# A change to a kernel

A Trainium2 kernel in Tile. Each change is traced through the code before it is run; then its result is given, and at the end why.

## The inputs

From the reference program:

~~~python
kernel_name = 'mk_sandwich_d1_jaxref_r8_52352d'
_drawn_inputs = setup_inputs
def setup_inputs(seed: int=0):
    np.random.seed(seed)
    _w = jnp.asarray
    def _L0_attn_setup():
        import jax, jax.numpy as jnp
        import numpy as np
        import math
        B, T, E = (2, 256, 256)
        G, QPG, D = (4, 4, 128)
        def sinusoidal_pe(t, d, dtype):
            pos = jnp.arange(t, dtype=jnp.float32)[:, None]
            i = jnp.arange(0, d, 2, dtype=jnp.float32)
            inv_freq = jnp.exp(-(jnp.log(10000.0) * i / d))
            ang = pos * inv_freq
            pe = jnp.zeros((t, d), dtype=jnp.float32)
            pe = pe.at[:, 0::2].set(jnp.sin(ang)).at[:, 1::2].set(jnp.cos(ang))
            return pe.astype(dtype)
        key = jax.random.key(seed)
        ks = jax.random.split(key, 6)
        s = lambda fan_in: 1.0 / math.sqrt(fan_in)
        return {'x': jax.random.normal(ks[0], (B, T, E), dtype=jnp.float32), 'wq': jax.random.uniform(ks[1], (E, G * QPG * D), jnp.float32, -s(E), s(E)), 'bq': jax.random.uniform(ks[2], (G * QPG * D,), jnp.float32, -s(E), s(E)), 'wkv': jax.random.uniform(ks[3], (E, 2 * G * D), jnp.float32, -s(E), s(E)), 'bkv': jax.random.uniform(ks[4], (2 * G * D,), jnp.float32, -s(E), s(E)), 'wo': jax.random.uniform(ks[5], (G * QPG * D, E), jnp.float32, -s(G * QPG * D), s(G * QPG * D))}
    _L0_attn_in = _L0_attn_setup()
    def _L0_ffn_setup():
        import jax, jax.numpy as jnp
        import numpy as np
        H = 256
        F = 176
        E = 64
        TOP_K = 6
        CAP = 64
        SCALE = 1.0
        F_SH = 2 * F
        B, S = (1, 256)
        key = jax.random.key(seed)
        ks = jax.random.split(key, 8)
        s = 0.02
        return {'hidden_states': jax.random.normal(ks[0], (B, S, H), jnp.float32), 'gate_w': jax.random.normal(ks[1], (E, H), jnp.float32) * s, 'w_gate': jax.random.normal(ks[2], (E, H, F), jnp.float32) * s, 'w_up': jax.random.normal(ks[3], (E, H, F), jnp.float32) * s, 'w_down': jax.random.normal(ks[4], (E, F, H), jnp.float32) * s, 'sh_gate': jax.random.normal(ks[5], (F_SH, H), jnp.float32) * s, 'sh_up': jax.random.normal(ks[6], (F_SH, H), jnp.float32) * s, 'sh_down': jax.random.normal(ks[7], (H, F_SH), jnp.float32) * s}
    _L0_ffn_in = _L0_ffn_setup()
    _d = {'L0_attn_x': _L0_attn_in['x'], 'L0_attn_wq': _L0_attn_in['wq'], 'L0_attn_bq': _L0_attn_in['bq'], 'L0_attn_wkv': _L0_attn_in['wkv'], 'L0_attn_bkv': _L0_attn_in['bkv'], 'L0_attn_wo': _L0_attn_in['wo'], 'L0_ffn_gate_w': _L0_ffn_in['gate_w'], 'L0_ffn_w_gate': _L0_ffn_in['w_gate'], 'L0_ffn_w_up': _L0_ffn_in['w_up'], 'L0_ffn_w_down': _L0_ffn_in['w_down'], 'L0_ffn_sh_gate': _L0_ffn_in['sh_gate'], 'L0_ffn_sh_up': _L0_ffn_in['sh_up'], 'L0_ffn_sh_down': _L0_ffn_in['sh_down']}
    _x0 = _d['L0_attn_x']
    _d['L0_attn_x'] = jax.random.normal(jax.random.fold_in(jax.random.key(seed), 1), (8, 512, 256), dtype=_x0.dtype)
    del _x0
    return _d
def setup_inputs(seed=0):
    import zlib
    import numpy as np
    out = dict(_drawn_inputs(seed))
    spreads = {}
    factors = {'L0_attn_bq': 2.822,
     'L0_ffn_gate_w': 3.506,
     'L0_ffn_w_gate': 2.861,
     'L0_ffn_w_up': 2.748,
     'L0_ffn_w_down': 2.758}
    for name, (base, spread) in spreads.items():
        noise = np.random.default_rng([zlib.crc32(name.encode()), seed]).standard_normal(out[name].shape)
        drawn = base * np.exp(spread * noise) if base else spread * noise
        out[name] = jnp.asarray(drawn.astype(out[name].dtype))
    for name, factor in factors.items():
        out[name] = (out[name] * factor).astype(out[name].dtype)
    return out
~~~

## The kernel

This version passes the check below. Parts that the changes do not touch are left out, as marked.

~~~python
import itertools
import math
from contextlib import ExitStack
import concourse.bass as bass
import concourse.tile as tile
from concourse import mybir
from concourse._compat import with_exitstack
from concourse.bass import ds, ts
from concourse.masks import make_identity
F32 = mybir.dt.float32
U32 = mybir.dt.uint32
I32 = mybir.dt.int32
# ... lines 13 to 16 left out
P = 128
B, T, E = 8, 512, 256
NT = B * T
NI = T // P
BS = 32
AT = [0, 4, 7, 9]
NB = AT[-1] + 1
NC = E // P
G, QPG, D = 4, 4, 128
NH = G * QPG
NX, F, TOPK, CAP = 64, 176, 6, 64
FC = F // 2
NM = NX // 2
FSH = 2 * F
SH_CHUNKS = [(0, 128), (128, 128), (256, 96)]
EPS = 1e-5
NEG = -3.0e38
BIG = 3.0e38
ROW = E + NX
WARM = 14
# ... lines 37 to 42 stand in the diff
    nc = tc.nc
    PSUM = bass.MemoryType.PSUM
    const = ctx.enter_context(tc.tile_pool(name="const", bufs=1))
# ... lines 46 to 52 stand in the diff
    x1_d = dram.tile([NT, E], F32, tag="x1_d", name="x1_d")
    xg_d = dram.tile([ET_ROWS + 1, ROW], F32, tag="xg_d", name="xg_d")
# ... lines 55 to 60 stand in the diff
    nc.gpsimd.memset(mhalf, -0.5)
    mhalf_abs = const.tile([P, NI], F32, tag="mhalf_abs", name="mhalf_abs")
    nc.gpsimd.memset(mhalf_abs, 0.5)
    def norm_scales(tiles, name):
        n = len(tiles)
        st = small.tile([P, n, 6], F32, tag="st", name=f"st_{name}")
# ... lines 67 to 86 left out
    def rows_of(d, first):
        return d[first : first + T, :].rearrange("(i p) e -> p i e", p=P)
# ... lines 89 to 94 left out
    def transpose_rows(dst, rows, name):
        for c in range(NC):
            pt = ps_s.tile([P, T], F32, tag="s", name=f"pt_{name}_{c}")
            for i in range(NI):
                nc.tensor.transpose(pt[:, ts(i, P)], rows[:, i, ts(c, P)], ident)
            (on_act, on_dve)[c](dst[:, c, :], pt)
    readings = []
    def exchange_rows(dst, rows, blocks, ex):
        for i in range(NI):
            nc.vector.transpose(blocks[:, :, :, i, :].rearrange("p k c t -> p c k t"),
                                rows[:, i, :E].rearrange("p (c k t) -> p c k t", c=NC, t=BS))
        for a in range(NI):
            nc.sync.dma_start(out=ex[:, a, :].rearrange("(k s) f -> s k f", s=BS),
                              in_=blocks[ts(a, BS)].rearrange("s k c i t -> s k (c i t)"))
        readings.append(lambda: nc.sync.dma_start(out=dst().rearrange("p a c i t -> p (a c i t)"),
                                                  in_=ex.rearrange("p a f -> p (a f)")))
    def in_order(xt, c):
        return xt[:, c, :] if len(xt.shape) == 3 else xt[:, :, c, :, :].rearrange("p a i t -> p i a t")
    def as_taken(out, xt):
        return out if len(xt.shape) == 3 else out.rearrange("p (i a t) -> p i a t", i=NI, a=NI)
    with ExitStack() as part:
        def pool(name, bufs):
            return part.enter_context(tc.tile_pool(name=name, bufs=bufs))
        wpool = pool("weights", 1)
        p1 = pool("p1", 1)
        p2 = pool("p2", 2)
        p3 = pool("p3", 2)
        ET = mybir.EngineType
        order = ExitStack()
        order.enter_context(tc.manual_schedule(engines={ET.PE, ET.DVE, ET.Activation, ET.Pool, ET.SP}))
# ... lines 125 to 128 left out
        def load_x(b):
            t = p2.tile([P, NI, E], F32, tag="x", name=f"x_{b}")
            rows = x[ts(b, T), :].rearrange("(i p) e -> p i e", p=P)
# ... lines 132 to 145 left out
        bq_sb = load(bq_t, [D, NH], "bq_sb")
        pe_sb = load(pe_t, [D, T], "pe_sb")
        bv_sb = load(bv.partition_broadcast(P), [P, G * D], "bv_sb")
        wq_sb = [load(wq[:, ts(g, QPG * D)].rearrange("(c p) n -> p c n", p=P), [P, NC, QPG * D], f"wq_sb{g}")
# ... lines 150 to 171 left out
        for odd in range(2):
            nc.gpsimd.memset(offs[ts(odd, CAP), :], float(NT + odd * (ET_ROWS + CAP)))
            nc.gpsimd.iota(own[ts(odd, CAP), :], pattern=[[0, 1]], base=0, channel_multiplier=1,
# ... lines 175 to 181 left out
        places = wpool.tile([P, CAP], F32, tag="places", name="places")
        nc.gpsimd.iota(places, pattern=[[1, CAP]], base=1, channel_multiplier=0,
                       allow_small_or_imprecise_dtypes=True)
        turn = wpool.tile([1, NM], F32, tag="turn", name="turn")
        nc.gpsimd.iota(turn, pattern=[[-1, NM]], base=NM, channel_multiplier=0,
                       allow_small_or_imprecise_dtypes=True)
        def zeros():
# ... lines 189 to 191 left out
            nc.sync.dma_start(out=y_d[ET_ROWS : ET_ROWS + CAP, :], in_=zero[:CAP, :E])
            yield
            for r in range(ET_ROWS + CAP, 2 * (ET_ROWS + CAP), P):
                n = min(P, 2 * (ET_ROWS + CAP) - r)
                nc.sync.dma_start(out=y_d[r : r + n, :], in_=zero[:n, :E])
                yield
        NK = B * NH
        seqs = {}
        live = {}
        po = {}
        def prepare(b):
            s = seqs[b] = {"kt": []}
            def rows():
# ... lines 205 to 207 left out
            def normal():
                mv, rs = s.pop("scales")
# ... lines 210 to 212 left out
            def turn():
                if 0 < b <= EARLY + 1:
                    blocks = p1.tile([P, NI, NC, NI, BS], F32, tag="y", name=f"xb_a{b}")
                    def rows():
                        s["rows"] = p1.tile([P, NI, NC, NI, BS], F32, tag="y", name=f"xr_a{b}")
                        return s["rows"]
                    exchange_rows(rows, s["xn"], blocks, exr_d[0])
                    return
                s["xnt"] = p2.tile([P, NC, T], F32, tag="xnt", name=f"xnt_{b}")
                transpose_rows(s["xnt"], s["xn"], f"a{b}")
            def sort():
                s["xnt"] = p2.tile([P, NC, T], F32, tag="xnt", name=f"xnt_{b}")
# ... lines 225 to 231 stand in the diff
                kt = p2.tile([D, T], F32, tag="kt", name=f"kt_{b}_{g}", bufs=5)
                nc.vector.scalar_tensor_tensor(kt, pk, bk_sb[:, g : g + 1], pe_sb, ALU.add, ALU.add)
                s["kt"].append(kt)
# ... lines 235 to 241 stand in the diff
                nc.vector.tensor_add(s["v"][:, i, :], pv, bv_sb)
            yield rows
            yield scales
            yield normal
            yield turn
            if 0 < b <= EARLY + 1:
                yield sort
            for g in range(G):
                yield lambda g=g: keys(g)
            for i in range(NI):
# ... lines 252 to 264 stand in the diff
            if i == 0:
                l["least"] = small.tile([P, NI], F32, tag="least", name=f"least_{k}")
                l["total"] = small.tile([P, NI], F32, tag="total", name=f"total_{k}")
            psc = ps_s.tile([P, T], F32, tag="s", name=f"psc_{k}_{i}")
            nc.tensor.matmul(psc[:, :w], lhsT=l["qt"][:, ts(i, P)], rhs=seqs[b]["kt"][h // QPG][:, :w],
                             start=True, stop=True)
            e = p2.tile([P, w], F32, tag=f"e{i}", name=f"e_{k}_{i}")
            nc.vector.tensor_tensor_reduce(
                out=e, in0=psc[:, :w], in1=mask[:, T - w :], scale=-1.0 / math.sqrt(D), scalar=BIG,
                op0=ALU.add, op1=ALU.min, accum_out=l["least"][:, i : i + 1])
# ... lines 275 to 277 left out
        def weigh(k):
            l = live[k]
            recip = small.tile([P, NI], F32, tag="recip", name=f"recip_{k}")
            nc.vector.reciprocal(recip, l["total"])
            engine = nc.gpsimd if k < NK - 1 else nc.vector
            for n, e in enumerate(l["e"]):
                engine.tensor_scalar(e, e, recip[:, n : n + 1], 1.0, ALU.mult, ALU.mult)
        def turned(k):
            l = live[k]
            eb = p2.tile([P, NI, NB, BS], F32, tag="eb", name=f"eb_{k}", bufs=1)
            for i in range(NI):
                for js in ([0, 1], [2, 3]):
# ... lines 290 to 294 left out
                    nc.vector.transpose(
                        blocks.rearrange("p c j t -> p j c t"),
                        l["e"][i][:, js[0] * P : (js[-1] + 1) * P].rearrange("p (j c t) -> p j c t", c=NI, t=BS))
            ex = ex_d[k % 2]
            for a in range(NI):
                nc.sync.dma_start(out=ex[:, a, :].rearrange("(c s) f -> s c f", s=BS),
                                  in_=eb[ts(a, BS)].rearrange("s c n t -> s c (n t)"))
            while readings:
                readings.pop()()
            l["et"] = p2.tile([P, NI, NB, BS], F32, tag="et", name=f"et_{k}")
            nc.sync.dma_start(out=l["et"].rearrange("s a n t -> s (a n t)"), in_=ex.rearrange("p a f -> p (a f)"))
        def turned_at_once(k, evictions=(on_act, on_dve) * 2):
            l = live[k]
            l["et"] = p2.tile([P, NI, NB, BS], F32, tag="et", name=f"et_{k}")
            for j in range(NI):
                pt = ps_s.tile([P, NI, NI, BS], F32, tag="s", name=f"pe_{k}_{j}")
                for i in range(j, NI):
                    nc.tensor.transpose(pt[:, i - j, :, :].rearrange("p a t -> p (a t)"), l["e"][i][:, ts(j, P)], ident)
                evictions[j](l["et"][:, :, AT[j] : AT[j] + NI - j, :].rearrange("p a n t -> p n a t"),
                             pt[:, : NI - j, :, :])
# ... lines 315 to 321 stand in the diff
            l["ao"] = p2.tile([D, T], F32, tag="ao", name=f"ao_{k}")
            ao, rows = l["ao"].rearrange("d (i a t) -> d i a t", i=NI, a=NI), pav.rearrange("d a i t -> d i a t")
            if k < NK - 1:
                on_act(ao, rows)
            else:
                on_dve(ao[:, :2], rows[:, :2])
                on_act(ao[:, 2:], rows[:, 2:])
        def project(k):
            b, h = divmod(k, NH)
            if h == 0:
                po[b] = [ps_o.tile([P, 2, E], F32, tag=f"o{n}", name=f"po_{b}_{n}") for n in range(2)]
            ao = live.pop(k)["ao"]
            for i in range(NI):
                nc.tensor.matmul(po[b][i // 2][:, i % 2, :], lhsT=ao[:, ts(i, P)], rhs=wo_sb[:, h, :],
                                 start=h == 0 and i % 2 == 0, stop=h == NH - 1, skip_group_check=True)
        keys = [None]
        def best(dst, src):
            for r in range(0, CAP, 8):
                nc.vector.max(dst[:, r : r + 8], src)
                if r + 8 < CAP:
                    nc.vector.match_replace(out=src, in_to_replace=dst[:, r : r + 8], in_values=src,
                                            imm_value=0.0)
# ... lines 344 to 350 stand in the diff
            nc.vector.tensor_reduce(most, pg, AX.X, ALU.max, negate=True)
            sc = p1.tile([P, NI, NX], F32, tag="sc", name=f"sc_{b}")
            total = small.tile([P, NI], F32, tag="gtotal", name=f"gtotal_{b}")
            for i in range(NI):
                nc.scalar.activation(sc[:, i, :], pg[:, i, :], AF.Exp, bias=most[:, i : i + 1],
                                     accum_out=total[:, i : i + 1])
# ... lines 357 to 360 left out
            left = p1.tile([P, NI, NX], F32, tag="sc", name=f"left_{b}")
# ... lines 362 to 365 left out
            yield
            nc.vector.memset(top[:, :, TOPK:], -1.0)
            for i in range(NI):
                nc.vector.match_replace(out=left[:, i, :], in_to_replace=top[:, i, :],
                                        in_values=xg[:, i, E:ROW], imm_value=-2.0)
            chosen = p1.tile([P, NI, NX], BF16, tag="chosen", name=f"chosen_{b}")
# ... lines 372 to 378 stand in the diff
                        nc.tensor.matmul(pp[:, i, :], lhsT=w, rhs=chosen[:, j, :], start=n == 0,
                                         stop=n == len(terms) - 1)
                base = table["base"]
                at = table["places"] = p1.tile([P, NI, NX], F32, tag="sc", name=f"places_{b}")
                nc.vector.tensor_add(at, pp[:, :NI, :], base.unsqueeze(1).to_broadcast([P, NI, NX]))
                nc.vector.tensor_mul(at, at, chosen)
                if b + 1 < B:
                    table["base"] = p1.tile([P, NX], F32, tag="base", name=f"base_{b + 1}", bufs=2)
                    nc.vector.tensor_add(table["base"], base, pp[:, NI, :])
                nc.sync.dma_start(out=rows_of(lxg_d, b * T - ET_ROWS)[:, :, :ROW], in_=xg)
                nc.sync.dma_start(out=rows_of(lxg_d, b * T - ET_ROWS)[:, :, ROW:], in_=at)
                yield
# ... lines 391 to 397 stand in the diff
            if b == 0:
                keys[0] = p2.tile([P, CAP + T // 2], F32, tag="keys", name="keys_0")
                nc.gpsimd.memset(keys[0][:, :CAP], 0.0)
            now = keys[0]
            nc.vector.scalar_tensor_tensor(now[:, CAP:], keyrow, float(-b * T), pc.rearrange("p j t -> p (j t)"),
                                           ALU.add, ALU.mult)
            keys[0] = p2.tile([P, CAP + T // 2], F32, tag="keys", name=f"keys_{b + 1}")
# ... lines 405 to 411 stand in the diff
            nc.vector.tensor_copy(both[:, CAP:], pm)
            first = p1.tile([NX, CAP], F32, tag="first", name="first")
            yield
# ... lines 415 to 421 stand in the diff
            none = p1.tile([P, NM], F32, tag="none", name="none")
            nc.vector.tensor_scalar(none, pk, 0.0, own, ALU.is_equal, ALU.mult)
            row = p1.tile([P, NM], F32, tag="row", name="row")
            nc.vector.tensor_scalar(row, pk, 0.0, float(ET_ROWS - NT), ALU.is_equal, ALU.mult)
            nc.vector.tensor_sub(row, row, pk)
            idx = p1.tile([P, NM, 2], U32, tag="idx", name="idx")
            nc.vector.tensor_scalar_add(idx[:, :, 0], row, float(NT))
            nc.vector.scalar_tensor_tensor(idx[:, :, 1], row, offs, none, ALU.add, ALU.add)
            table["idx"], table["first"] = idx, first
        def free_slots():
            first, both = table["first"], p1.tile([NX, 2 * CAP], F32, tag="both", name="taken")
            nc.vector.tensor_scalar(both[:, :CAP], first, 0.0, None, ALU.is_gt)
            taken = p1.tile([NX, 1], F32, tag="taken", name="taken_sum")
            nc.vector.tensor_reduce(taken, both[:, :CAP], AX.X, ALU.add)
            nc.vector.tensor_scalar(both[:, CAP:], ident[:NX, :NX], taken, None, ALU.mult)
            onesf = p1.tile([NX, P], F32, tag="onesf", name="onesf")
            nc.vector.memset(onesf, 1.0)
# ... lines 439 to 445 stand in the diff
            nc.vector.tensor_copy(table["base"], pf[:, 0, :])
            any_ = p1.tile([1, NM], F32, tag="any", name="any")
            nc.vector.tensor_reduce(any_, pf[0:1, 1, :].rearrange("o (m k) -> o m k", k=2), AX.X, ALU.max)
            yield
            lst = p1.tile([1, 1 + NM], F32, tag="lst", name="lst")
            nc.vector.tensor_reduce(lst[:, 0:1], any_, AX.X, ALU.add)
            nc.vector.tensor_scalar(lst[:, 0:1], lst[:, 0:1], -1.0, 0.0, ALU.add, ALU.max)
            nc.vector.tensor_mul(any_, any_, turn)
            for r in range(0, NM, 8):
                nc.vector.max(lst[:, 1 + r : 9 + r], any_)
                if r + 8 < NM:
# ... lines 457 to 459 left out
            work = table["work"] = p1.tile([1, 1 + NM], I32, tag="work", name="work")
            nc.vector.tensor_copy(work[:, 0:1], lst[:, 0:1])
            nc.vector.tensor_scalar(lst[:, 1:], lst[:, 1:], -1.0, float(NM), ALU.mult, ALU.add)
            nc.vector.tensor_scalar_min(work[:, 1:], lst[:, 1:], float(NM - 1))
        table, pairs = {}, {}
        def start_pair(m):
            l = pairs[m] = {"m": m}
            l["gx"] = p3.tile([P, ROW], F32, tag="gx", name=f"gx_{m}", bufs=3)
# ... lines 468 to 470 left out
        def load_gate_up(key):
            l, queue = pairs[key], nc.sync if key == "late" else nc.scalar
            m = l["m"]
            l["wgu"] = p3.tile([P, 2, 2, 2, F], F32, name=f"wgu_{key}", **l.get("wgu_at", {"tag": "wgu"}))
            for k, w in enumerate((w_gate, w_up)):
                queue.dma_start(out=l["wgu"][:, :, k, :, :].rearrange("p e c f -> p e (c f)"),
                                in_=w[ds(m * 2, 2)].rearrange("e (p c) f -> p e (c f)", p=P))
        def load_down(key):
            l, queue = pairs[key], nc.sync if key == "late" else nc.scalar
            m = l["m"]
            l["wd"] = p3.tile([FC, 2, 2, E], F32, name=f"wd_{key}", **l.get("wd_at", {"tag": "wd"}))
            queue.dma_start(out=l["wd"].rearrange("p e c h -> p e (c h)"),
                            in_=w_down[ds(m * 2, 2)].rearrange("e (p c) h -> p e (c h)", p=FC))
        def turn_rows(key):
            l = pairs[key]
            pt = ps_s.tile([P, 2, P], F32, tag="s", name=f"ptx_{key}")
            rows = l["gx"][:, :E].rearrange("s (p c) -> s c p", c=2)
            for c in range(2):
                nc.tensor.transpose(pt[:, c, :], rows[:, c, :], ident)
            l["gxt"] = p3.tile([P, 2, P], F32, tag="gxt", name=f"gxt_{key}")
            on_dve(l["gxt"], pt)
            l["gw"] = p3.tile([P, 2], F32, tag="gw", name=f"gw_{key}", bufs=4)
# ... lines 493 to 499 stand in the diff
                                     rhs=l["wgu"][:, e, :, c, :], start=c == 0, stop=c == 1)
            l["hid"] = p3.tile([P, F], F32, tag="xhid", name=f"hid_{key}")
            nc.scalar.activation(l["hid"], pgu[:, 0, :], AF.Tanh, scale=0.5)
            l["pgu"] = pgu
        def gate_up_hidden(key):
            l = pairs[key]
            pgu = l.pop("pgu")
            nc.vector.scalar_tensor_tensor(l["hid"], l["hid"], 1.0, pgu[:, 0, :], ALU.add, ALU.mult)
            nc.vector.scalar_tensor_tensor(l["hid"], l["hid"], 0.5, pgu[:, 1, :], ALU.mult, ALU.mult)
        def turn_hidden(key):
            l = pairs[key]
            pt = ps_s.tile([P, 2, P], F32, tag="s", name=f"pth_{key}")
            cols = l["hid"].rearrange("s (p c) -> s c p", c=2)
            for c in range(2):
                nc.tensor.transpose(pt[:FC, c, :], cols[:, c, :], ident)
            l["ht"] = p3.tile([FC, 2, P], F32, tag="ht", name=f"ht_{key}")
# ... lines 516 to 522 stand in the diff
                                     rhs=l["wd"][:, e, c, :], start=c == 0, stop=c == 1)
            dd = l["dd"] = p3.tile([P, E], F32, tag="dd", name=f"dd_{key}", bufs=3)
            if key == "late":
                on_act(dd, pd)
                return
            for e in range(2):
                rows = slice(e * CAP, (e + 1) * CAP)
                nc.scalar.mul(dd[rows, :], pd[rows, :], l["gw"][rows, e : e + 1])
        def scatter(m):
            nc.gpsimd.indirect_dma_start(
                out=y_d[:, :], out_offset=bass.IndirectOffsetOnAxis(ap=table["idx"][:, m, 1:2], axis=0),
                in_=pairs.pop(m)["dd"], in_offset=None, compute_op=ALU.add)
        def marks(m, scores, places_, name, pool, tag):
            at = small.tile([P, 2, NI, 2], F32, tag="at", name=f"at_{name}")
            for n, t in enumerate((places_, scores)):
                nc.vector.tensor_copy(at[:, n, :, :], t[:, :, ds(m * 2, 2)])
            t = pool.tile([P, 2, NI, 2, CAP], F32, tag=tag, name=f"marks_{name}")
            shape = [P, NI, 2, CAP]
            nc.vector.tensor_tensor(t[:, 0], at[:, 0].unsqueeze(3).to_broadcast(shape),
                                    places.unsqueeze(1).unsqueeze(1).to_broadcast(shape), ALU.is_equal)
            nc.vector.tensor_tensor(t[:, 1], t[:, 0], at[:, 1].unsqueeze(3).to_broadcast(shape), ALU.mult)
            return t[:, 0].rearrange("p i e c -> p i (e c)"), t[:, 1].rearrange("p i e c -> p i (e c)")
        def gather(key, parts):
            pt = ps_s.tile([P, 2, P], F32, tag="s", name=f"ptx_{key}")
            terms = [(xg[:, i, :E].rearrange("s (p c) -> s c p", c=2), mark[:, i, :])
                     for xg, mark in parts for i in range(NI)]
            for c in range(2):
                for n, (rows, mark) in enumerate(terms):
                    nc.tensor.matmul(pt[:, c, :], lhsT=rows[:, c, :], rhs=mark, start=n == 0, stop=n == len(terms) - 1)
            gxt = pairs[key]["gxt"] = p3.tile([P, 2, P], F32, tag="gxt", name=f"gxt_{key}")
            on_dve(gxt, pt)
        def turn_scores(marked, name, pool, tag, bufs=None):
            pt = ps_s.tile([P, T], F32, tag="s", name=f"pgt_{name}")
            for i in range(NI):
                nc.tensor.transpose(pt[:, ts(i, P)], marked[:, i, :], ident)
            gt = pool.tile([P, T], F32, tag=tag, name=f"gt_{name}", bufs=bufs)
            on_act(gt, pt)
            return gt
        def experts():
# ... lines 562 to 564 left out
            for m in range(NM + 5):
                if m < NM:
                    start_pair(m)
                for behind_, step in ((5, down), (3, gate_up), (4, turn_hidden), (1, load_gate_up), (3, load_down)):
                    if 0 <= m - behind_ < NM:
                        step(m - behind_)
                yield
                if 0 <= m - 3 < NM:
                    gate_up_hidden(m - 3)
                if 0 <= m - 5 < NM:
                    scatter(m - 5)
                if 0 <= m - 2 < NM:
# ... lines 577 to 579 left out
                if m == NM + 4:
# ... lines 581 to 595 left out
        def finish(b, tags):
            ys = [q.tile([P, NI, E], F32, tag=tag, name=f"y{n}_{b}") for n, (q, tag) in enumerate(tags[:2])]
            for k in range(2):
                nc.scalar.dma_start(out=ys[k], in_=rows_of(y_d, k * (ET_ROWS + CAP) + b * T))
# ... lines 600 to 611 left out
        def shared(b, xt2, l, banks="mmmmmm"):
            hid = p1.tile([P, len(SH_CHUNKS), T], F32, tag="hid", name=f"hid_{b}")
            banks, todo = iter(banks), {}
            def part(py, n):
                fw = SH_CHUNKS[n][1]
                for i in range(NI):
                    nc.tensor.matmul(py[i // 2][:, i % 2, :], lhsT=hid[:fw, n, ts(i, P)], rhs=sd_sb[:fw, n, :],
                                     start=n == 2 and i % 2 == 0, stop=False, skip_group_check=True)
            def late(py):
                l["y"] = p1.tile([P, NI, E], F32, tag="y", name=f"y_{b}")
                for i in range(NI):
                    nc.tensor.matmul(py[i // 2][:, i % 2, :], lhsT=l["gt"][:, ts(i, P)], rhs=l["dd"], start=False,
                                     stop=True, skip_group_check=True)
                    if i % 2:
                        on_act(l["y"][:, i - 1 : i + 1, :], py[i // 2])
                nc.sync.dma_start(out=rows_of(ly_d, b * T - ET_ROWS), in_=l["y"])
            l |= {"late": late, "part": part, "hidden": lambda n: todo.pop(n)()}
            for n, (f0, fw) in reversed(list(enumerate(SH_CHUNKS))):
                mw = min(P, fw + NX // 2)
# ... lines 631 to 637 stand in the diff
                    pgu.append(pp)
                if fw < P:
                    l["lg"] = p1.tile([NX, T], F32, tag="y", name=f"lg_{b}")
                    on_act(l["lg"][: NX // 2, :], pgu[0][fw:, :])
                    on_act(l["lg"][NX // 2 :, :], pgu[1][fw:, :])
                gs = (p2.tile([P, T], F32, tag="qt", name=f"gs_{b}_{n}") if b == B - 2 and n == 0 else
                      p2.tile([P, T], F32, tag="gs", name=f"gs_{b}_{n}", bufs=1))
                nc.scalar.activation(gs[:fw, :], pgu[0][:fw, :], AF.Tanh, scale=0.5)
                def hidden(n=n, fw=fw, gs=gs, pgu=pgu):
                    nc.vector.scalar_tensor_tensor(gs[:fw, :], gs[:fw, :], 1.0, pgu[0][:fw, :], ALU.add, ALU.mult)
                    nc.vector.scalar_tensor_tensor(hid[:fw, n, :], gs[:fw, :], 0.5, pgu[1][:fw, :], ALU.mult, ALU.mult)
                todo[n] = hidden
                yield
                if b != B - 2 or n == 2:
                    todo.pop(n)()
                    yield
            if b >= B - 2:
                return
            def products(i, py, first, last):
                for n, (f0, fw) in enumerate(SH_CHUNKS):
                    nc.tensor.matmul(py, lhsT=hid[:fw, n, ts(i, P)], rhs=sd_sb[:fw, n, :], start=first and n == 0,
# ... lines 659 to 665 stand in the diff
                    if b >= EARLY:
                        nc.tensor.matmul(py[:, k, :], lhsT=l["gt"][:, ts(i, P)], rhs=l["dd"], start=False, stop=True,
                                         skip_group_check=True)
                on_act(y[:, ts(n, 2), :], py)
            yield
            nc.sync.dma_start(out=rows_of(y_d, b * T) if b < EARLY else rows_of(ly_d, b * T - ET_ROWS), in_=y)
            yield
        def feed_forward(b):
            xt, sums = seqs[b]["x"], po.pop(b)
            l = {}
            def copies():
                l["o"] = p1.tile([P, NI, E], F32, tag="xn", name=f"o_{b}")
                for n in range(2):
                    nc.scalar.copy(l["o"][:, ts(n, 2), :], sums[n])
            def scales(src, name):
                l["scales"] = norm_scales(tiles_of(src), f"{name}{b}")
            def residual_sums():
                mv, rs = l.pop("scales")
# ... lines 684 to 689 left out
            def rows():
                mv, rs = l.pop("scales")
# ... lines 692 to 694 left out
            def turn():
                if b < EARLY - 1:
                    l["xt2"] = p1.tile([P, NI, NC, NI, BS], F32, tag="xt2", name=f"xt2_{b}")
                    blocks = p1.tile([P, NI, NC, NI, BS], F32, tag="xn", name=f"xb_f{b}")
# ... lines 699 to 708 left out
            def go(which, n=1):
                return lambda: [next(l[which]) for _ in range(n)]
            steps = {
                "2D": copies, "3M": lambda: scales(l["o"], "o"), "4A": residual_sums,
                "5M": lambda: scales(xt, "f"), "5B": store, "6A": rows,
                "6M": turn, "7A": shared_gate, "7B": go("f"), "8A": gate,
                "8D": go("r"), "9D": go("r"),
# ... lines 716 to 718 left out
            if b < EARLY:
                steps |= {"10A": go("r"), "10D": go("r", 2),
# ... lines 721 to 745 left out
        def last_part(before, spare):
# ... lines 747 to 796 left out
            py = l["py"] = [ps_o.tile([P, 2, E], F32, tag=f"o{n}", name=f"py_{b}_{n}") for n in range(2)]
# ... lines 798 to 807 left out
                nc.tensor.matmul(py[i // 2][:, i % 2, :], lhsT=gt[:, ts(i, P)], rhs=pairs["late"]["dd"],
                                 start=False, stop=True, skip_group_check=True)
            return py, xt
        def last_output(py, x1):
# ... lines 812 to 816 left out
            for i in range(NI):
                nc.vector.bn_stats(st[:, i, :], py[i // 2][:, i % 2, :])
# ... lines 819 to 826 left out
            y = p2.tile([P, NI, E], F32, tag="xnt", name=f"y_{b}")
            for i in range(2):
                nc.vector.tensor_scalar(y[:, i, :], py[0][:, i, :], mv[:, i, 0:1], None, ALU.subtract)
            for i in range(2, NI):
                nc.scalar.activation(y[:, i, :], py[1][:, i - 2, :], AF.Identity, bias=down[:, i : i + 1])
            rs = small.tile([P, NI], F32, tag="rs", name=f"rs_y{b}")
            nc.vector.reciprocal(rs, root)
            for i in range(NI):
                nc.vector.scalar_tensor_tensor(x1[:, i, :], y[:, i, :], rs[:, i : i + 1], x1[:, i, :], ALU.mult, ALU.add)
                if i % 2:
                    nc.sync.dma_start(out=rows_of(out, b * T)[:, i - 1 : i + 1, :], in_=x1[:, i - 1 : i + 1, :])
        EARLY_TAGS = [(p3, "wgu"), (p3, "wd")]
        def finish_early():
            rows = [finish(b, EARLY_TAGS + [[(p1, "xn"), (p2, "xnt")][b % 2]]) for b in range(EARLY)]
            yield
            for t in range(4 * EARLY + 4):
                for b in range(EARLY):
                    if 0 <= t - 4 * b < 8:
                        next(rows[b])
                yield
        units = list(prepare(0))
        rest = {"0B": units[9:10], "0D": units[10:11], "1B": units[11:12], "1D": units[5:6], "2B": units[6:7],
# ... lines 849 to 857 left out
        FIRST_FREE = (EARLY + 1) * NH + 6
        def side(s, place):
            behind.pop(f"{s}{place}", lambda: None)()
            if not b:
                for u in rest.get(f"{s}{place}", ()):
                    u()
# ... lines 864 to 869 stand in the diff
                ahead = prepare(b + 1)
                readings.append(next(ahead))
            if 0 <= k - 1 < NK - 2:
                turned(k - 1)
            if twice and not finishing:
# ... lines 875 to 880 stand in the diff
            weigh(k)
            side(s, "A")
            if 3 <= k < NK - 1:
                project(k - 3)
            side(s, "B")
            if active and not finishing:
# ... lines 887 to 894 stand in the diff
            if b <= EARLY and s == 8:
# ... lines 896 to 905 stand in the diff
                table["m"] = nc.values_load(work[0:1, 1:2], (ET.DVE, ET.SP), min_val=0, max_val=NM - 1)
                pairs["late"] = {"m": table["m"], "wgu_at": {"tag": "wgu_late", "bufs": 1},
                                 "wd_at": {"tag": "wd_late", "bufs": 1}}
                load_gate_up("late")
            if k == FIRST_FREE + 2:
                load_down("late")
            if s == 2 and b:
                behind = feed_forward(b - 1)
            side(s, "D")
            if s == 6 and b == EARLY + 1:
                ahead = prepare(b + 1)
            for _ in range((0, 0, 0, 0, 0, 0, 1, 0, 1, 1, 2, 1, 1, 1, 2, 1)[s] if b == EARLY + 1 else 0 if b > EARLY else
                           (0, 0, 0, 0, 0, 0, 0, 1, 0, 0, 1, 1, 2, 1, 2, 2)[s]):
                next(ahead)()
            twice = active and k > EARLY * NH + NH
            if twice and not finishing:
                next(routed, None)
            if finishing and k < NK - 1:
# ... lines 924 to 926 left out
        mix(NK - 2)
        project(NK - 3)
        project(NK - 2)
        turned_at_once(NK - 1)
        mix(NK - 1)
        project(NK - 1)
        sums, *last = last_part(behind, routed)
        order.close()
        with tc.For_i(0, table["rest"], 1) as n:
            m = nc.values_load(table["work"][0:1, ds(n + 2, 1)], (ET.DVE, ET.SP), min_val=0, max_val=NM - 1)
            pairs["late"] = {"m": m}
            load_gate_up("late")
            load_down("late")
            parts, gts = [], []
            for b in range(EARLY, B):
                q, tag = [(p1, "hid"), (p2, "v"), (p2, "v")][b - EARLY]
                xg = q.tile([P, NI, LROW], F32, tag=tag, name=f"rest_xg_{b}")
                nc.sync.dma_start(out=xg, in_=rows_of(lxg_d, b * T - ET_ROWS))
                q, tag = [(p1, "y"), (p2, "x"), (p1, "xt2")][b - EARLY]
                mark, marked = marks(m, xg[:, :, E:ROW], xg[:, :, ROW:], f"rest_{b}", q, tag)
                parts.append((xg, mark))
                gts.append(turn_scores(marked, f"rest_{b}", p2, "kt", 5))
            gather("late", parts)
            gate_up("late")
            gate_up_hidden("late")
            turn_hidden("late")
            down("late")
            for i in range(NI):
                nc.tensor.matmul(sums[i // 2][:, i % 2, :], lhsT=gts[-1][:, ts(i, P)], rhs=pairs["late"]["dd"],
                                 start=False, stop=True, skip_group_check=True)
            for b in range(EARLY, B - 1):
# ... lines 958 to 964 stand in the diff
                for _ in output(b, y, residual(b, p1, "xn")):
                    pass
        with tc.manual_schedule(engines={ET.PE, ET.DVE, ET.Activation, ET.Pool, ET.SP}):
            last_output(sums, *last)
def _positions():
    import numpy as np
    f = np.float32
    inv = np.exp(-(np.log(f(10000.0)) * np.arange(0, D, 2, dtype=f) / f(D))).astype(f)
    ang = np.arange(T, dtype=f)[:, None] * inv
    pe = np.zeros((T, D), f)
    pe[:, 0::2], pe[:, 1::2] = np.sin(ang), np.cos(ang)
    return pe.T
def kernel(**inputs):
# ... lines 978 to 981 left out
    bkv = a["L0_attn_bkv"].reshape(G, 2, D)
    ins = {
        "x": a["L0_attn_x"].reshape(NT, E),
        "wq": a["L0_attn_wq"],
        "bq_t": a["L0_attn_bq"].reshape(NH, D).T,
        "wkv": a["L0_attn_wkv"],
        "bk_t": bkv[:, 0].T,
        "bv": bkv[:, 1].reshape(G * D),
# ... lines 990 to 1001 left out
    for name, v in ins.items():
        v = np.ascontiguousarray(v)
        arrays[f"in_{name}"] = v
        args.append(nc.dram_tensor(f"in_{name}", v.shape, mybir.dt.from_np(v.dtype), kind="ExternalInput").ap())
# ... lines 1006 to 1010 left out
~~~

## The check

Each version is built for the chip and then run in the instruction-level simulator with its race detector on. The run must end, and the outputs must be finite and agree with the reference within bounds. A version can fail by a data race, a semaphore race, a deadlock, NaN or inf, wrong values, a read of memory that it has not written, or a refusal by the build. The simulator fills memory that was never written with NaN and refuses most reads of bytes that still belong to an earlier tile. Tile gives a tile its slot at its first write; tiles of one tag take their slots in the order in which the code first writes them, while other ready work may be reordered; a deadlock over slots is found when the kernel is built.

## Change 1, to the kernel above

~~~diff
--- before.py
+++ after.py
@@ -37,6 +37,8 @@
 EARLY = 5
 ET_ROWS = EARLY * T
 LROW = ROW + NX
+TH = T // 2
+PAIR_FROM, PAIR_TO = QPG, (EARLY + 1) * NH
 @with_exitstack
 def sandwich_kernel(ctx, tc, x, wq, bq_t, wkv, bk_t, bv, wo, gate_wt, w_gate, w_up, w_down,
                     sh_gate_t, sh_up_t, sh_down_t, pe_t, out):
@@ -46,7 +48,8 @@
     dram = ctx.enter_context(tc.tile_pool(name="dram", bufs=1, space=bass.MemoryType.DRAM))
     small = ctx.enter_context(tc.tile_pool(name="small", bufs=4))
     ps_s = ctx.enter_context(tc.tile_pool(name="ps_s", bufs=3, space=PSUM))
-    ps_m = ctx.enter_context(tc.tile_pool(name="ps_m", bufs=3, space=PSUM))
+    ps_m = ctx.enter_context(tc.tile_pool(name="ps_m", bufs=2, space=PSUM))
+    ps_b = ctx.enter_context(tc.tile_pool(name="ps_b", bufs=1, space=PSUM))
     ps_o = ctx.enter_context(tc.tile_pool(name="ps_o", bufs=1, space=PSUM))
     ex_d = [dram.tile([P, NI, NB * BS], F32, tag=f"ex{n}_d", name=f"ex{n}_d") for n in range(2)]
     exr_d = [dram.tile([P, NI, NC * NI * BS], F32, tag=f"exr{n}_d", name=f"exr{n}_d") for n in range(2)]
@@ -55,6 +58,12 @@
     y_d = dram.tile([2 * (ET_ROWS + CAP), E], F32, tag="y_d", name="y_d")
     lxg_d = dram.tile([NT - ET_ROWS, LROW], F32, tag="lxg_d", name="lxg_d")
     ly_d = dram.tile([NT - ET_ROWS, E], F32, tag="ly_d", name="ly_d")
+    banks = {"late": False, "count": 0}
+    def bank(shape, name):
+        banks["count"] += 1
+        if banks["late"] and banks["count"] % 3 == 0:
+            return ps_b.tile(shape, F32, tag="b", name=name)
+        return ps_m.tile(shape, F32, tag="m", name=name)
     ident = const.tile([P, P], F32, tag="ident", name="ident")
     make_identity(nc, ident)
     mhalf = const.tile([P, NI], F32, tag="mhalf", name="mhalf")
@@ -225,7 +234,7 @@
                 for c in range(NC):
                     nc.gpsimd.tensor_copy(as_taken(s["xnt"][:, c, :], s["rows"]), in_order(s["rows"], c))
             def keys(g):
-                pk = ps_m.tile([P, T], F32, tag="m", name=f"pk_{b}_{g}")
+                pk = bank([P, T], f"pk_{b}_{g}")
                 for c in range(NC):
                     nc.tensor.matmul(pk, lhsT=wkv_sb[:, c, g, 0, :], rhs=s["xnt"][:, c, :],
                                      start=c == 0, stop=c == NC - 1)
@@ -235,7 +244,7 @@
             def values(i):
                 if i == 0:
                     s["v"] = p2.tile([P, NI, G * D], F32, tag="v", name=f"v_{b}")
-                pv = ps_m.tile([P, G * D], F32, tag="m", name=f"pv_{b}_{i}")
+                pv = bank([P, G * D], f"pv_{b}_{i}")
                 for c in range(NC):
                     nc.tensor.matmul(pv, lhsT=s["xnt"][:, c, ts(i, P)], rhs=wkv_sb[:, c, :, 1, :],
                                      start=c == 0, stop=c == NC - 1)
@@ -252,13 +261,87 @@
                 yield lambda i=i: values(i)
         def queries(k):
             b, h = divmod(k, NH)
-            pq = ps_m.tile([P, T], F32, tag="m", name=f"pq_{k}")
+            pq = bank([P, T], f"pq_{k}")
             for c in range(NC):
                 nc.tensor.matmul(pq, lhsT=wq_sb[h // QPG][:, c, ts(h % QPG, D)], rhs=seqs[b]["xnt"][:, c, :],
                                  start=c == 0, stop=c == NC - 1)
             qt = p2.tile([D, T], F32, tag="qt", name=f"qt_{k}")
             nc.vector.scalar_tensor_tensor(qt, pq, bq_sb[:, h : h + 1], pe_sb, ALU.add, ALU.add)
             live[k] = {"qt": qt, "e": []}
+        joined = {}
+        def join_heads(g):
+            tag, more = (("wd", {}), ("wgu", {}), ("wgu", {}), ("wgu_late", {"bufs": 1}))[g]
+            t = p3.tile([P, 4, 2, D], F32, tag=tag, name=f"heads_{g}", **more)
+            w = wq_sb[g].rearrange("p c (n k d) -> p c k n d", k=2, d=D)
+            nc.gpsimd.tensor_add(t[:, 0], w[:, 0, 1], w[:, 1, 1])
+            nc.gpsimd.tensor_sub(t[:, 1], t[:, 0], w[:, 0, 0])
+            nc.gpsimd.tensor_sub(t[:, 2], w[:, 0, 0], w[:, 0, 1])
+            nc.gpsimd.tensor_sub(t[:, 3], w[:, 1, 0], t[:, 1])
+            joined[g] = t
+        def join_rows(b):
+            xnt = seqs[b]["xnt"].rearrange("p c (u t) -> p c u t", u=2)
+            if "rows" not in joined:
+                joined["rows"] = p3.tile([P, 4, TH], F32, tag="wd", name="rows_joined")
+            t = joined["rows"]
+            nc.gpsimd.tensor_sub(t[:, 0], xnt[:, 0, 1], xnt[:, 0, 0])
+            nc.gpsimd.tensor_sub(t[:, 1], xnt[:, 1, 1], t[:, 0])
+            nc.gpsimd.tensor_sub(t[:, 2], xnt[:, 1, 1], xnt[:, 0, 1])
+            nc.gpsimd.tensor_sub(t[:, 3], xnt[:, 1, 0], t[:, 1])
+        asked = {}
+        def factors(k):
+            b, h = divmod(k, NH)
+            g, n = h // QPG, h % QPG // 2
+            raw = wq_sb[g].rearrange("p c (n k d) -> p c k n d", k=2, d=D)
+            x = seqs[b]["xnt"].rearrange("p c (u t) -> p c u t", u=2)
+            t = joined["rows"]
+            return {1: (raw[:, 0, 0, n], x[:, 0, 0]), 2: (raw[:, 1, 0, n], x[:, 1, 0]),
+                    3: (joined[g][:, 3, n], x[:, 1, 1]), 4: (raw[:, 1, 1, n], t[:, 3]),
+                    5: (joined[g][:, 0, n], t[:, 0]), 6: (joined[g][:, 1, n], t[:, 1]),
+                    7: (joined[g][:, 2, n], t[:, 2])}
+        def product(out, factor, first=False, last=False):
+            nc.tensor.matmul(out, lhsT=factor[0], rhs=factor[1], start=first, stop=last, skip_group_check=True)
+        def ask(k):
+            f = factors(k)
+            h = k % NH
+            if k % 4:
+                both = p3.tile([D, 2, T], F32, tag="wd_late", name=f"qt_{k}", bufs=1)
+                qt = [both[:, n] for n in range(2)]
+            else:
+                qt = [p2.tile([D, T], F32, tag="qt", name=f"qt_{k + n}") for n in range(2)]
+            for n in range(2):
+                live[k + n] = {"qt": qt[n], "e": []}
+            l = asked[k] = {"f": f}
+            front = bank([P, 2, TH], f"pq_{k}")
+            l["back"] = back = ps_b.tile([P, 2, TH], F32, tag="b", name=f"pq_{k + 1}")
+            product(front[:, 0], f[1], first=True)
+            product(front[:, 1], f[2], last=True)
+            product(back[:, 0], f[6], first=True)
+            product(back[:, 1], f[7])
+            l["r"] = r = [p3.tile([D, TH], F32, tag=tag, name=f"{tag}_{k}") for tag in ("gxt", "ht")]
+            for u in range(2):
+                nc.vector.tensor_add(r[u], front[:, 0], pe_sb[:, ts(u, TH)])
+            nc.vector.scalar_tensor_tensor(qt[0][:, :TH], front[:, 1], bq_sb[:, h : h + 1], r[0], ALU.add, ALU.add)
+            nc.vector.tensor_add(r[0], back[:, 0], r[0])
+        def ask_fifth(k):
+            l = asked[k]
+            product(l["back"][:, 0], l["f"][5])
+        def answer(k):
+            l, h = asked[k], k % NH
+            back, r = l["back"], l["r"]
+            nc.vector.tensor_add(r[1], back[:, 0], r[1])
+            nc.vector.scalar_tensor_tensor(live[k + 1]["qt"][:, TH:], back[:, 1], bq_sb[:, h + 1 : h + 2], r[1],
+                                           ALU.add, ALU.add)
+        def ask_rest(k):
+            l, h = asked.pop(k), k % NH
+            back, r = l["back"], l["r"]
+            product(back[:, 1], l["f"][4], last=True)
+            third = ps_s.tile([P, TH], F32, tag="s", name=f"third_{k}")
+            product(third, l["f"][3], first=True, last=True)
+            nc.vector.scalar_tensor_tensor(live[k + 1]["qt"][:, :TH], back[:, 1], bq_sb[:, h + 1 : h + 2], r[0],
+                                           ALU.add, ALU.add)
+            nc.vector.scalar_tensor_tensor(live[k]["qt"][:, TH:], third, bq_sb[:, h : h + 1], r[1], ALU.add, ALU.add)
+        def in_pairs(k):
+            return k % 2 == 0 and PAIR_FROM <= k < PAIR_TO
         def scores(k, i):
             b, h = divmod(k, NH)
             w, l = (i + 1) * P, live[k]
@@ -315,7 +398,7 @@
         def mix(k):
             b, h = divmod(k, NH)
             l, g = live[k], h // QPG
-            pav = ps_m.tile([P, NI, NI, BS], F32, tag="m", name=f"pav_{k}")
+            pav = bank([P, NI, NI, BS], f"pav_{k}")
             for j in range(NI):
                 nc.tensor.matmul(pav[:, :, j:, :], lhsT=seqs[b]["v"][:, j, ts(g, D)],
                                  rhs=l["et"][:, :, AT[j] : AT[j] + NI - j, :], start=j == 0, stop=j == NI - 1)
@@ -344,7 +427,7 @@
                 yield
         def route(b, xg, l):
             lg = l.pop("lg")
-            pg = ps_m.tile([P, NI, NX], F32, tag="m", name=f"pg_{b}")
+            pg = bank([P, NI, NX], f"pg_{b}")
             for i in range(NI):
                 nc.tensor.transpose(pg[:, i, :], lg[:, ts(i, P)], ident[:NX, :NX])
             most = small.tile([P, NI], F32, tag="most", name=f"most_{b}")
@@ -372,7 +455,7 @@
             nc.vector.tensor_scalar(chosen, left, 0.0, None, ALU.is_lt)
             if b >= EARLY:
                 yield
-                pp = ps_m.tile([P, NI + 1, NX], F32, tag="m", name=f"pp_{b}")
+                pp = bank([P, NI + 1, NX], f"pp_{b}")
                 for i in range(NI + 1):
                     terms = [(ones, j) for j in range(i)] + [(upto, i)] * (i < NI)
                     for n, (w, j) in enumerate(terms):
@@ -391,7 +474,7 @@
                 return
             nc.sync.dma_start(out=rows_of(xg_d, b * T), in_=xg[:, :, :ROW])
             yield
-            pc = ps_m.tile([P, 2, P], F32, tag="m", name=f"pc_{b}")
+            pc = bank([P, 2, P], f"pc_{b}")
             for j in range(NI):
                 nc.tensor.matmul(pc[ts(j // 2, NX), j % 2, :], lhsT=chosen[:, j, :], rhs=identb,
                                  start=True, stop=True)
@@ -405,7 +488,7 @@
             yield
             yield from best(keys[0][:, :CAP], now)
         def tables():
-            pm = ps_m.tile([NX, CAP], F32, tag="m", name="pm")
+            pm = bank([NX, CAP], "pm")
             nc.tensor.matmul(pm, lhsT=ident[:, NX:], rhs=keys[0][:, :CAP], start=True, stop=True)
             both = p1.tile([NX, 2 * CAP], F32, tag="both", name="both")
             nc.vector.tensor_copy(both[:, :CAP], keys[0][:NX, :CAP])
@@ -415,7 +498,7 @@
             for n, _ in enumerate(best(first, both)):
                 if n % 2:
                     yield
-            pk = ps_m.tile([P, NM], F32, tag="m", name="pslot")
+            pk = bank([P, NM], "pslot")
             cols = ident[:NX, :NX].rearrange("p (m k) -> p k m", k=2)
             for odd in range(2):
                 nc.tensor.matmul(pk[ts(odd, CAP), :], lhsT=first, rhs=cols[:, odd, :], start=True, stop=True)
@@ -439,7 +522,7 @@
             room = p1.tile([NX, 1], F32, tag="room", name="room")
             nc.vector.tensor_scalar(room, first[:, CAP - 1 :], 0.0, None, ALU.is_equal)
             yield
-            pf = ps_m.tile([P, 2, NX], F32, tag="m", name="pfree")
+            pf = bank([P, 2, NX], "pfree")
             nc.tensor.matmul(pf[:, 0, :], lhsT=onesf, rhs=both[:, CAP:], start=True, stop=True)
             nc.tensor.matmul(pf[0:1, 1, :], lhsT=room, rhs=ident[:NX, :NX], start=True, stop=True)
             table["base"] = p1.tile([P, NX], F32, tag="base", name=f"base_{EARLY}", bufs=2)
@@ -493,7 +576,7 @@
             nc.vector.tensor_copy(l["gw"], l["gx"][:, E + 2 * key : E + 2 * key + 2])
         def gate_up(key):
             l = pairs[key]
-            pgu = ps_m.tile([P, 2, F], F32, tag="m", name=f"pgu_{key}")
+            pgu = bank([P, 2, F], f"pgu_{key}")
             for c in range(2):
                 for e in range(2):
                     nc.tensor.matmul(pgu[ts(e, CAP)], lhsT=l["gxt"][:, c, ts(e, CAP)],
@@ -516,7 +599,7 @@
             on_dve(l["ht"], pt[:FC])
         def down(key):
             l = pairs[key]
-            pd = ps_m.tile([P, E], F32, tag="m", name=f"pd_{key}")
+            pd = bank([P, E], f"pd_{key}")
             for c in range(2):
                 for e in range(2):
                     nc.tensor.matmul(pd[ts(e, CAP), :], lhsT=l["ht"][:, c, ts(e, CAP)],
@@ -631,7 +714,8 @@
                 pgu = []
                 for w_sb, name in ((sg_sb, "psg"), (su_sb, "psu")):
                     tag = next(banks)
-                    pp = {"m": ps_m, "s": ps_s}[tag].tile([P, T], F32, tag=tag, name=f"{name}_{b}_{n}")
+                    pp = (bank([P, T], f"{name}_{b}_{n}") if tag == "m" else
+                          ps_s.tile([P, T], F32, tag=tag, name=f"{name}_{b}_{n}"))
                     for c in range(NC):
                         nc.tensor.matmul(as_taken(pp[:mw, :], xt2), lhsT=w_sb[:, c, ds(f0, mw)], rhs=in_order(xt2, c),
                                          start=c == 0, stop=c == NC - 1)
@@ -659,7 +743,7 @@
                                      stop=last and n == len(SH_CHUNKS) - 1, skip_group_check=True)
             y = l["y"] = p1.tile([P, NI, E], F32, tag="y", name=f"y_{b}")
             for n in range(2):
-                py = ps_m.tile([P, 2, E], F32, tag="m", name=f"py_{b}_{n}")
+                py = bank([P, 2, E], f"py_{b}_{n}")
                 for k in range(2):
                     i = 2 * n + k
                     products(i, py[:, k, :], k == 0, b < EARLY)
@@ -864,6 +948,8 @@
         for k in range(NK):
             b, s = divmod(k, NH)
             active = k >= EARLY * NH + 14
+            if in_pairs(k + 1):
+                answer(k + 1)
             scores(k, 0)
             scores(k, 1)
             if s == 6 and b <= EARLY:
@@ -875,6 +961,9 @@
                 next(routed, None)
             scores(k, 2)
             scores(k, 3)
+            if in_pairs(k + 1):
+                ask_rest(k + 1)
+                banks["late"] = k + 1 == PAIR_TO - 2
             if k == NK - 1:
                 project(k - 3)
                 turned_at_once(k - 1, (on_dve,) * NI)
@@ -887,8 +976,10 @@
                 next(routed, None)
             if s == 9 and b <= EARLY + 1:
                 next(ahead)()
-            if k + 1 < NK:
+            if k + 1 < PAIR_FROM or PAIR_TO <= k + 1 < NK:
                 queries(k + 1)
+            if in_pairs(k + 2):
+                ask(k + 2)
             if finishing:
                 next(routed, None)
             side(s, "M")
@@ -896,10 +987,16 @@
                 next(ahead)()
             if k >= 2:
                 mix(k - 2)
+            if in_pairs(k + 2):
+                ask_fifth(k + 2)
             if active and not finishing:
                 next(routed, None)
             if k < NH + 7:
                 next(zeroing, None)
+            if k in (0, 3, 6, 9):
+                join_heads((k // 3 + 1) % G)
+            if k == 0 or s == 13 and b < EARLY:
+                join_rows(b + 1 if k else 0)
             if k == FIRST_FREE:
                 work = table["work"]
                 table["rest"] = nc.values_load(work[0:1, 0:1], min_val=0, max_val=NM - 1)
@@ -958,7 +1055,7 @@
                 y = p2.tile([P, NI, E], F32, tag="xnt", name=f"rest_y_{b}")
                 nc.sync.dma_start(out=y, in_=rows_of(ly_d, b * T - ET_ROWS))
                 for i in range(NI):
-                    py = ps_m.tile([P, E], F32, tag="m", name=f"rest_py_{b}_{i}")
+                    py = bank([P, E], f"rest_py_{b}_{i}")
                     nc.tensor.matmul(py, lhsT=gts[b - EARLY][:, ts(i, P)], rhs=pairs["late"]["dd"], start=True, stop=True)
                     nc.vector.tensor_add(y[:, i, :], y[:, i, :], py)
                 nc.sync.dma_start(out=rows_of(ly_d, b * T - ET_ROWS), in_=y)
~~~

### Trace

1. The diff, hunk by hunk.
- Constants: `TH` = 256, `PAIR_FROM` = 4, `PAIR_TO` = 96.
- PSUM pools: `ps_m` goes from 3 to 2 buffers, and `ps_b` (tag "b", 1) is new.
- `bank()` picks tag "m", or "b" on every third call once `banks["late"]` is set.
- `keys` and `values` now use `bank`.
- `queries` uses `bank`. New functions: `join_heads` (tags wd, wgu, wgu, wgu_late), `join_rows` (wd), `factors`, `ask` (qt or wd_late, "m", "b", gxt, ht), `ask_fifth`, `answer`, `ask_rest` (tag "s").
- `mix`, `route`, `tables`, `gate_up`, `down`, `shared` and the rest loop use `bank`.
- Main loop: `answer(k+1)` stands before the scores, `ask_rest(k+1)` after them, `ask(k+2)` replaces most `queries`, `ask_fifth(k+2)` follows `mix`, and the joins follow that.

2. PSUM count. Tag "s" 3, "m" 2, "b" 1, and `ps_o` tags o0 and o1 give 8 banks, the same as 3+3+2 before. `front` and `back` are [P, 2, 256] F32 = 2048 B, one bank each. This closes.

3. Does the seven-product algebra give q? Let Akc be the weights of head k, chunk c, and Bcu be half u of chunk c. `join_heads` gives S1 = A21+A22, S2 = S1-A11, S3 = A11-A21, S4 = A12-S2. `join_rows` gives T1 = B12-B11, T2 = B22-T1, T3 = B22-B12, and t3 = B21-T2. Products: M1 = A11·B11, M2 = A12·B21, M3 = S4·B22, M4 = A22·t3, M5 = S1·T1, M6 = S2·T2, M7 = S3·T3.
- `ask`: first half of head 0 = M1+M2+pe+bq, correct. r0 becomes M1+M6+pe0.
- `answer`: r1 = M1+pe1+(M6+M5), and second half of head 1 = M7+bq+r1, correct.
- `ask_rest`: first half of head 1 = (M7+M4)+bq+r0, correct since t3 carries the flipped sign. Second half of head 0 = M3+bq+r1, correct.

4. Written bits. `product(back[:, 0], f[6], first=True)` clears the bits of the bank; `product(back[:, 1], f[7])` finds them clear and overwrites. Then `ask_fifth` adds to half 0 and `ask_rest` adds M4 to half 1, where the bits are set. The Trainium skill's PSUM page states this rule: a write without first_mm adds where the bit is set and overwrites where it is clear. No second first_mm hits that bank before `ask_rest`. Vector reads between these writes touch the same tile, so they are ordered. This closes.

5. Are the joined operands written before use? `join_heads` runs at k = 0, 3, 6, 9 for g = 1, 2, 3, 0. g=1 is needed by `ask(4)` at k=2, g=2 by `ask(8)` at k=6, g=3 by `ask(12)` at k=10, g=0 by `ask(16)` at k=14. All come later. `join_rows(b+1)` runs at s=13, after `ask_rest(14)` of that s, the last reader of the old rows, and before `ask` of the next sequence at s=14. By the printed per-slot counts, `sort` falls at s=10 for these sequences, so `xnt` exists. Its inputs are SBUF only, legal for GpSimd.

6. Slots in p3. wd holds heads_0 and rows_joined (4096 B each, against 2·2·256·4 = 4096 B). wgu holds heads_1 and heads_2, wgu_late holds heads_3. The last reader is `ask_rest(94)` at k=93; `active` begins at k=94. gxt and ht tiles of 1024 B rotate over two buffers. This closes on the printed lines.

7. Slots of wd_late: `both` serves pairs 6, 10, 14 and so on. `both` of pair 6 is last read by `scores(7, 3)`; the next, pair 10, is first written at k=8. This closes.

8. Slots of tag "qt" in p2, two buffers (`p2 = pool("p2", 2)`, no `bufs` in `queries` or `ask`). First trips by hand:
- k=0 and 1: `queries(1)`, `queries(2)` write qt_1 and qt_2.
- k=2: `scores(2, 0..3)` read qt_2. `queries(3)` writes qt_3 in the slot of qt_1. `ask(4)` has `k % 4` = 0, so it makes qt_4 and qt_5 under tag "qt". Its only qt write is `qt[0][:, :TH]`: qt_4 takes the slot of qt_2, whose reads came earlier.
- k=3: the top of the loop has `if in_pairs(k + 1): answer(k + 1)`, so `answer(4)` writes `live[k + 1]["qt"][:, TH:]`, the first write of qt_5. The two slots hold qt_3 and qt_4.

9. Can qt_3 or qt_4 be released first? qt_4 is read by `scores(4, i)` at k=4 and written again by `ask_rest(4)`. qt_3 is read by the four matmuls of `scores(3, i)`, all written after `answer(4)`. So the Vector instruction in `answer(4)` must wait until `scores(3, 3)` has run on the tensor engine.

10. Could the tensor engine run ahead and finish those four? Each takes a bank: `psc = ps_s.tile([P, T], F32, tag="s", ...)`, three buffers. Matmuls for i = 0, 1, 2 may fill them. The fourth needs psc_3_0 released, and its reader is `nc.vector.tensor_tensor_reduce(out=e, in0=psc[:, :w], ...)`, a Vector instruction issued after `answer(4)`. Could that reduce overtake? `order.enter_context(tc.manual_schedule(engines={ET.PE, ET.DVE, ...}))` fixes the written order for Vector too, and the skill's tensor-engine page says the Vector queue is strict FIFO. So the reduce stays behind the blocked write.

11. The cycle: `answer(4)` on Vector waits for the slot of qt_3; qt_3 waits for the matmul of `scores(3, 3)`; that matmul waits for a bank of tag "s"; the bank waits for the Vector reduce of psc_3_0; the reduce stands behind `answer(4)`. Before the change this did not arise, since `queries(k + 1)` wrote the next qt after `scores(k, 3)`, into the slot of qt_(k-1).

12. Does it recur? For pair 8, qt_9 is first written at k=7 and the slots come from qt_4 and qt_5, last read at k=4 and k=5; heads 6 and 7 live in wd_late. No cycle there. Only the seam between `queries(3)` and `ask(4)` has it.

13. Other places. The "b" bank of `ask(k)` is free after `ask_rest(k)` at k-1, before `ask(k+2)` at k. `banks["late"]` turns true only at k=93, after the last pair. With "m" down to two, `shared` may hold two banks across a `yield`; many of its placement lines and the `banks` arguments are left out, so that is not judged.

14. Weighing. The algebra, bits and joined tiles hold. The slot cycle at k=3 follows from printed lines, on the fixed order, independent of timing. It is met when the slots are assigned, before any value is computed, so the build is expected to find a deadlock.

Verdict before the run: it deadlocks (chance of passing: 4 in 100).

### Result

The version deadlocked.

~~~text
DeadlockException: Deadlock detected!
Tile qt_5_393 (needed by I-416, InstTensorScalarPtr from kernel.py::332) is waiting for a slot of tag 'qt' of pool 'p2' (bufs=2); all of that tag's slots are held by qt_3_390, qt_4_392.
Tile psc_3_3_447 (needed by I-448, InstMatmult from kernel.py::352) is waiting for a slot of tag 's' of pool 'ps_s' (bufs=3); all of that tag's slots are held by psc_3_0_419, psc_3_1_424, psc_3_2_442.
If the tiles on a line above must be live at the same time, raise bufs= for their tag or give some of them another tag.
  line 1104, in kernel: with tile.TileContext(nc) as tc:
~~~

## Trying a fix

Steps 8 to 11 found this fault. I-416 is the first write of qt_5, in `answer(4)` at k=3, while qt_3 and qt_4 hold both slots; psc_3_3 waits behind psc_3_0 to psc_3_2. Only this seam needs `answer` behind `scores(3, 3)`, still before `ask_rest(4)`.

~~~diff
--- before.py
+++ after.py
@@ -949,5 +949,5 @@
             b, s = divmod(k, NH)
             active = k >= EARLY * NH + 14
-            if in_pairs(k + 1):
+            if in_pairs(k + 1) and k + 1 > PAIR_FROM:
                 answer(k + 1)
             scores(k, 0)
@@ -963,4 +963,6 @@
             scores(k, 3)
             if in_pairs(k + 1):
+                if k + 1 == PAIR_FROM:
+                    answer(k + 1)
                 ask_rest(k + 1)
                 banks["late"] = k + 1 == PAIR_TO - 2
~~~

At k=3 the first write of qt_5 now follows all four reads of qt_3 and their Vector reductions, so it takes that slot; `ask_rest(4)` still finds `r[1]` finished. Later pairs keep their order, and no buffer is added. The remaining risk is a second fault that the first one hid: two "m" banks where `shared` holds a pair across a yield, or slots at left-out placements. Passing is somewhat likelier than not. Chance of passing: 64 in 100.

The patched version passed the check.

The run confirms that the build now orders every instruction and that the values stay within bounds; the patched version was not run on a chip. The patch cures the fault. It changes the order at one place: at k=3 the reads of `answer(4)` no longer stand ahead of the scores, so the M4 product of `ask_rest(4)` waits for them there. The other 45 pairs keep their order, and the printed lines show no other place to mend.

## Why change 1 failed

The deciding rule is that a tile takes its slot at its first write and holds it until its last use, and that, under a fixed engine order, no later instruction of an engine can pass a blocked one to free a slot. It comes from the language and the check's own description. Before the change, `queries(k + 1)` first wrote each head's "qt" tile after `scores(k, 3)`, behind the readers of the earlier heads' tiles.

On a chip. The build stops while the instructions are being ordered, so no program exists and nothing reaches a chip.

The trace in hindsight. The forecast of a deadlock was right, by the true cause. Steps 8 to 11 decided it, and both lines of the message match them, holders included. Step 10 rested on `tc.manual_schedule` fixing Vector's order, and the message bears that out. The patched version keeps the algebra, the joined tiles and two "m" buffers, and it passed, so for the check it also settles the `shared` placement that step 13 left unjudged over left-out lines.

To carry over. When a change moves a tile's first write ahead of the last readers of the tile whose slot it takes, under a fixed engine order, follow the wait. Check whether those readers are later instructions of the blocked engine, or wait for one through data or through another slot, such as a PSUM bank, above all at the first trip where old and new schemes share a tag.
